# A change to a kernel

A Trainium2 kernel in raw Bass. Each change is traced through the code before it is run; then its result is given, and at the end why.

## The inputs

From the reference program:

~~~python
kernel_name = 'mk_adj_preln_d4_adj_r2_88bc3b'
~~~

The reference program's inputs, by name, type and shape:

~~~text
x: float32 [1354, 512]
adj: float32 [1354, 1354]
L1_gnn_adj_scaling_factor: float32 []
L1_gnn_weight: float32 [512, 512]
L1_gnn_wgt_alpha: float32 []
L1_gnn_act_alpha: float32 []
L1_gnn_act_alpha2: float32 []
L2_gnn_W1: float32 [512, 64]
L2_gnn_W2: float32 [64, 64]
L2_gnn_W3: float32 [512, 64]
L2_gnn_U1_0: float32 [512, 512]
L2_gnn_U1_1: float32 [512, 512]
L2_gnn_U2_0: float32 [512, 512]
L2_gnn_U2_1: float32 [512, 512]
L2_gnn_gamma: float32 [512]
L2_gnn_beta: float32 [512]
L3_gnn_W: float32 [8, 512, 64]
L3_gnn_a1: float32 [8, 64]
L3_gnn_a2: float32 [8, 64]
L3_gnn_W1: float32 [256, 512]
L3_gnn_b1: float32 [256]
L3_gnn_W2: float32 [128, 256]
L3_gnn_b2: float32 [128]
L3_gnn_W3: float32 [256, 128]
L3_gnn_b3: float32 [256]
L3_gnn_W4: float32 [512, 256]
L3_gnn_b4: float32 [512]
~~~

## The kernel

This version passes the check below. Parts that the changes do not touch are left out, as marked.

~~~python
import concourse.bass as bass
from concourse import mybir
F32 = mybir.dt.float32
BF16 = mybir.dt.bfloat16
ALU = mybir.AluOpType
ACT = mybir.ActivationFunctionType
AX_X = mybir.AxisListType.X
N, D, P = 1354, 512, 128
NT = -(-N // P)
NP = NT * P
DC = D // P
HEADS, HD, ATTN = 8, 64, 64
# ... lines 13 to 16 left out
LEAD_ROWS = ((range(0, 2), range(9, NT)),) * 2
OWN_ROWS = range(2, 9)
# ... lines 19 to 21 left out
EPS = 1e-5
EARLY = 7
FAR = -1.0e30
ALPHA = 0.2
def build(nc, ins, out, spill, rows_dram):
    sem_names = """
# ... lines 28 to 30 left out
        p2_added p3_product p3_added p4_product p4_added q_a q_b xi_ready xi_turned xi_copied
        sup_done sup_a sup_b sup_c q_ready q_staged logits nmax exp_done pt_turned pt_copied
        att_done ln_stats ln_affine ln_tile pads_ready h3_ready h3_turned h3_copied g0_done g1_done qk_done
# ... lines 34 to 47 stand in the diff
    def region(words):
        at[0] += words
        assert at[0] <= WORDS, at[0]
        return at[0] - words
    def view(off, words):
        return arena[:, off:off + words]
    def nodes(off):
        return view(off, NT * D).rearrange("p (t d) -> p t d", d=D)
    oF = [region(NT * D) for _ in range(4)]
    F = [nodes(o) for o in oF]
# ... lines 58 to 60 left out
    oU = region(4224) + 128
    scratch0 = view(oE + NT * N, N // 2).bitcast(BF16)
    U = view(oU, 2 * DC * D).rearrange("p (u c d) -> p u c d", u=2, c=DC)
    oST = region(2 * NP)
    ST = [view(oST + b * NP, NP) for b in range(2)]
    STk = [s.rearrange("p (k n) -> p k n", n=P) for s in ST]
    oPT = region(2 * NP)
    PT = [view(oPT + b * NP, NP) for b in range(2)]
    QKT = view(region(NP), NP)
    oXA = region(2 * D)
    XA = [view(oXA + b * D, D) for b in range(2)]
    oHT = region(2 * D)
    HT = [view(oHT + b * D, D) for b in range(2)]
    HTc = [h.rearrange("p (c n) -> p c n", n=P) for h in HT]
    ones = view(region(P), P)
    oL = region(3 * NT * HEADS)
# ... lines 77 to 89 stand in the diff
    OWN_SCRATCH = [ps[:, 1536:1536 + N], scratch0]
    ACT_SCRATCH = [view(oHT + 704 * i, N // 2).bitcast(BF16) for i in range(2)]
    bound, signs, base = deg, rsum, rad
    def bank(i, w=512):
        return ps[:, i * 512:i * 512 + w]
# ... lines 95 to 103 left out
    stats = view(oQS, 6 * NT).rearrange("p (t s) -> p t s", s=6)
# ... lines 105 to 107 left out
    q16 = view(oE + 11 * NP // 2, NT * D // 2).bitcast(BF16).rearrange("p (t d) -> p t d", d=D)
    mean_var = view(oQS + 80, 2 * NT).rearrange("p (t j) -> p t j", j=2)
    SPLIT_AT = (3, 5, 7)
# ... lines 111 to 131 stand in the diff
    BY_POOL = [k for k in range(NT) if k not in BY_VECTOR]
    HEAD_BANKS = 5
    low = ps[:, 5 * 512:5 * 512 + N]
    sums = QKT[:, 0:N]
    heads2 = view(oE + 4 * NP, N)
# ... lines 137 to 144 stand in the diff
    c1 = view(oC + 300, NT * HEADS).rearrange("p (t h) -> p t h", h=HEADS)
    c2 = view(oC + 400, NT * HEADS).rearrange("p (t h) -> p t h", h=HEADS)
    abc = view(oC + 500, NT * 16).rearrange("p (t j) -> p t j", j=16)
# ... lines 148 to 156 left out
    def tiles(body, after_two=None):
        def run(e):
            body(0, 0, 0)
            body(1, 1, 0)
            if after_two:
                after_two()
            with e.Fori(1, NT // 2) as p:
                body(2 * p, 0, p)
                body(2 * p + 1, 1, p)
            body(NT - 1, 0, NT // 2)
        return run
    def two_back(e, sem, t, base=0):
        if not isinstance(t, int) or t >= 2:
            e.wait_ge(sem, t + (base - 1))
# ... lines 171 to 176 stand in the diff
        return 2.0 ** -min(r + 1, ROUNDS)
    def col(c, t):
        return c[:, bass.ds(t, 1)]
    def end_stage(e, i):
        e.drain().then_inc(stage[i], 1)
        e.wait_ge(stage[i], 5)
    TURNED = ([58, 60, 86, 88, 91, 94], [58, 60, 87, 90, 92, 95])
# ... lines 184 to 186 left out
    G0_KEPT = [4, 6, 7, 9, 11, 12, 14, 16, 17, 19, 21]
    G1_KEPT = [5, 7, 8, 10, 12, 13, 15, 17, 18, 20, 21]
# ... lines 189 to 194 stand in the diff
    MOVES = TRIALS - PAIR
    block = nc.Block()
    with block:
        @block.sync
        def _(e):
            def at_block(t, b):
                e.dma_start(ST[b], ins["adjT_blocks"][bass.ds(t, 1), :, :].rearrange("o p n -> (o p) n")).then_inc(S[f"at{b}_in"], 16)
            def split_block(t):
                if t >= 2:
                    e.wait_ge(S["a_rest"], t - 1)
                e.dma_start(PT[t % 2], ins["adjT_blocks"][t:t + 1, :, :].rearrange("o p n -> (o p) n")).then_inc(S[f"row{t % 2}_in"], 16)
            def load_at_blocks(used, first=0):
                for t in range(first, NT):
                    two_back(e, S[used], t)
                    at_block(t, t % 2)
# ... lines 210 to 215 stand in the diff
                if t >= 2:
                    e.wait_ge(S["deg_done"], t - 1)
                    e.wait_ge(S["rsum_done"], t - 1)
                e.dma_start(ST[b], ins["adj_rows"][t * P:(t + 1) * P, :]).then_inc(S[f"row{b}_in"], 16)
                e.dma_start(PT[b], ins["adjT_rows"][t * P:(t + 1) * P, :]).then_inc(S[f"row{b}_in"], 16)
            e.dma_start(scal[:, 0:5], ins["scalars"]).then_inc(S["scal_in"], 16)
            e.dma_start(w_raw.rearrange("p (c d) -> p c d", d=D), ins["L1_gnn_weight"].rearrange("(c p) d -> p c d", p=P)).then_inc(S["w_in"], 16)
# ... lines 223 to 233 left out
            e.dma_start(U[:, 0], ins["L2_gnn_U1_0"].rearrange("(c p) d -> p c d", p=P)).then_inc(S["u_in"], 16)
            e.dma_start(U[:, 1], ins["L2_gnn_U1_1"].rearrange("(c p) d -> p c d", p=P)).then_inc(S["u_in"], 16)
            e.wait_ge(S["p1_product"], NT)
            at_block(0, 0)
# ... lines 238 to 244 stand in the diff
            e.wait_ge(S["g1_done"], NT)
            e.dma_start(U[:, 0], ins["L2_gnn_U2_0"].rearrange("(c p) d -> p c d", p=P)).then_inc(S["u_in"], 16)
            e.dma_start(U[:, 1], ins["L2_gnn_U2_1"].rearrange("(c p) d -> p c d", p=P)).then_inc(S["u_in"], 16)
            e.wait_ge(S["att_done"], NT)
            load_at_blocks("p4_product")
# ... lines 250 to 275 stand in the diff
            def load_ab(h, b):
                for i in range(2):
                    e.dma_start(AB[b][i], rows_dram[bass.ds(h + 8 + 8 * i, 1), 0:N].to_broadcast([P, N])).then_inc(S[f"ab{b}_in"], 16)
            load_ab(0, 0)
            load_ab(1, 1)
            end_stage(e, 10)
            def inverse_rows(pair):
                mine = rows_dram[2 * pair:2 * pair + 2, :]
                e.wait_ge(S["head_kept"], 12 * (pair + 1))
                for u in range(2):
                    e.dma_start(mine[u:u + 1, :], QKT[u * HD:u * HD + 1, :]).then_inc(S["sums_out"], 16)
                e.wait_ge(S["sums_out"], 48 * pair + 32)
                e.dma_start(by_node, mine.rearrange("u (p k) -> p u k", k=NT)).then_inc(S["sums_in"], 16)
# ... lines 289 to 293 left out
                for u in range(2):
                    e.dma_start(inv[u * HD:(u + 1) * HD, :], mine[u:u + 1, 0:N].to_broadcast([HD, N])).then_inc(S["inv_in"], 16)
# ... lines 296 to 304 left out
            e.dma_start(m4, ins["M4"].rearrange("(c p) m -> p c m", p=P)).then_inc(S["mlp_in"], 16)
            e.dma_start(b4b, ins["b4_b"]).then_inc(S["mlp_in"], 16)
            e.dma_start(bcols[:, 0:5], ins["bcols"]).then_inc(S["mlp_in"], 16)
# ... lines 308 to 312 left out
            e.dma_start(out[full * P:N, :], F[0][0:N - full * P, full, :]).then_inc(S["out_stored"], 16)
            e.wait_ge(S["out_stored"], 48)
        @block.gpsimd
        def _(e):
# ... lines 317 to 327 stand in the diff
                e.memset(QS[b][0:ATTN, :], 0.0).then_inc(S["pads_ready"], 1)
            ops = [0]
            def step(ins_):
                ops[0] += 1
                ins_.then_inc(S["ctl"], 1)
                e.wait_ge(S["ctl"], ops[0])
            for s in range(2):
                e.wait_ge(S["exp_done"], NT * (s + 1))
                for g, rows in enumerate(LEAD_ROWS[s]):
# ... lines 337 to 340 left out
                    for j in range(TRIALS):
                        c = slice(rows[j % PAIR], rows[j % PAIR] + 1)
                        n = TRIALS * (2 * s + g) + j
# ... lines 344 to 355 stand in the diff
                    e.wait_ge(S["t_ready"], h * len(BY_POOL) + (i + 1))
                    e.tensor_tensor(out=TP[k % 4], in0=TP[k % 4], in1=maskT[:, k, 0:N], op=ALU.add).then_inc(S["t_masked"], 1)
        @block.scalar
        def _(e):
            roots = [0]
            def root_of(width_, first=0):
                roots[0] += 1
                e.wait_ge(S["sqrt_in"], roots[0])
                e.activation(root[:, first:first + width_], rad[:, first:first + width_], ACT.Sqrt).then_inc(S["sqrt_out"], 1)
            e.wait_ge(S["w12_done"], 1)
            e.activation(WQK[:, :, 0:ATTN], ps[:, 7 * 512:7 * 512 + DC * ATTN].rearrange("p (c m) -> p c m", m=ATTN), ACT.Copy).then_inc(S["w12_kept"], 1)
            def norm_relu(ready, i):
                e.wait_ge(S["ln_affine"], i + 1)
# ... lines 369 to 463 left out
            def move(s, g, j):
                t = LEAD_ROWS[s][g][j % PAIR]
                e.wait_ge(S["verdict"], TRIALS * (2 * s + g) + j + 1)
                e.activation(mid[:, t:t + 1], ge[:, t:t + 1], ACT.Identity, scale=width(j // PAIR + 1),
                             bias=mid[:, t:t + 1]).then_inc(S["lead_moved"], 1)
# ... lines 469 to 481 left out
            def turned(s, t):
                e.wait_ge(S["pt_turned"], NT * s + t + 1)
                if s or t >= 2:
                    e.wait_ge(S["att_done"], NT * s + t - 1)
                e.activation(ST[t % 2], ps[:, 0:NP], ACT.Copy).then_inc(S["pt_copied"], 1)
# ... lines 487 to 495 left out
            def scores(t):
                e.wait_ge(S["qk2_done"], t + 1)
                e.activation(QKT[:, t * P:(t + 1) * P], bank(6 + t % 2, P), ACT.Copy).then_inc(S["qk2_kept"], 1)
# ... lines 499 to 526 left out
            def visit_second(slot):
                for t in range(NT):
                    if XU_KEPT[t] == slot:
                        keep_xu(t)
                    if G2_KEPT[t] == slot:
# ... lines 532 to 537 stand in the diff
            lead(0, 1, visit_first)
# ... lines 539 to 547 left out
            stage_q(1, 0, 0)
# ... lines 549 to 583 stand in the diff
            end_stage(e, 10)
            def head(h):
# ... lines 586 to 588 left out
                e.activation(WS[b][:, :, b * HD:(b + 1) * HD], Wh[:, :, h * HD:(h + 1) * HD], ACT.Copy).then_inc(S["wh_staged"], 1)
# ... lines 590 to 627 left out
        def _(e):
            chain = [0]
            roots = [0]
            def link(ins_):
                chain[0] += 1
                ins_.then_inc(S["link"], 1)
                e.wait_ge(S["link"], chain[0])
            def ts(out_, in_, s1, s2, op0, op1=None):
                if op1 is None:
                    return e.tensor_scalar(out_, in_, s1, None, op0)
                return e.tensor_scalar(out_, in_, s1, s2, op0, op1)
# ... lines 639 to 647 left out
            def layer_norm_stats(src):
                def body(t, b, p):
                    e.bn_stats(out=stats[:, t, :], in_=src[:, t, :]).then_inc(S["ln_stats"], 1)
                return body
            def layer_norm_columns(i):
                e.wait_ge(S["ln_stats"], NT * (i + 1))
                me, se, mo, so = (stats[:, :, j] for j in (1, 2, 4, 5))
                link(e.tensor_tensor(out=lt[0], in0=me, in1=mo, op=ALU.add))
                link(e.tensor_tensor(out=lt[1], in0=me, in1=mo, op=ALU.subtract))
                link(e.tensor_tensor(out=lt[1], in0=lt[1], in1=lt[1], op=ALU.mult))
                link(e.tensor_tensor(out=lt[2], in0=se, in1=so, op=ALU.add))
                link(ts(lt[2], lt[2], 1.0 / D, EPS, ALU.mult, ALU.add))
                e.scalar_tensor_tensor(out=rad, in0=lt[1], scalar=0.25, in1=lt[2], op0=ALU.mult, op1=ALU.add).then_inc(S["sqrt_in"], 1)
                inverse_root(NT, lna)
                e.scalar_tensor_tensor(out=lnb, in0=lt[0], scalar=-0.5, in1=lna, op0=ALU.mult, op1=ALU.mult).then_inc(S["ln_affine"], 1)
# ... lines 663 to 695 left out
                e.tensor_scalar(col(rad, t), col(deg, t), 1e-30, None, ALU.max).then_inc(S["sqrt_in"], 1)
# ... lines 697 to 828 left out
            def add_p3(t):
                e.wait_ge(S["p3_product"], t + 1)
                e.wait_ge(S["g0_kept"], t + 1)
                e.scalar_tensor_tensor(out=F[2][:, t, :], in0=bank(6 + t % 2), scalar=rinv[:, t:t + 1], in1=F[2][:, t, :],
                                       op0=ALU.mult, op1=ALU.add).then_inc(S["p3_added"], 1)
            def add_p4(t):
                e.wait_ge(S["p4_product"], t + 1)
                e.wait_ge(S["xu_kept"], t + 1)
                e.scalar_tensor_tensor(out=F[0][:, t, :], in0=bank(6 + t % 2), scalar=rinv[:, t:t + 1], in1=F[0][:, t, :],
                                       op0=ALU.mult, op1=ALU.add).then_inc(S["p4_added"], 1)
            def add_attention(t):
                e.wait_ge(S["att_done"], NT + t + 1)
                e.wait_ge(S["rk_ready"], NT + t + 1)
                e.scalar_tensor_tensor(out=F[0][:, t, :], in0=bank(6 + t % 2), scalar=rk[:, t:t + 1], in1=F[0][:, t, :],
# ... lines 843 to 848 stand in the diff
                    e.wait_ge(S["pt_turned"], n - 1)
                Et, Pt, sc = E[:, t, :], PT[b][:, 0:N], ps[:, 1536:1536 + N + 1]
                e.scalar_tensor_tensor(out=Pt, in0=Et, scalar=col(hi, t), in1=Et, op0=ALU.is_gt, op1=ALU.mult,
                                       accum_out=col(Fm, t)).then_inc(S["pick0"], 1)
                e.wait_ge(S["pick0"], n + 1)
                e.tensor_tensor(out=Rem[b], in0=col(tau, t), in1=col(Fm, t), op=ALU.subtract).then_inc(S["pick1"], 1)
                e.scalar_tensor_tensor(out=Et, in0=Et, scalar=col(lo, t), in1=Et, op0=in_bracket, op1=ALU.mult).then_inc(S["pick1"], 1)
                e.wait_ge(S["pick1"], 2 * n + 2)
                e.tensor_tensor_scan(sc[:, 1:N + 1], Et, Pt, 0.0, ALU.add, ALU.subtract).then_inc(S["pick2"], 1)
                e.wait_ge(S["pick2"], n + 1)
                e.scalar_tensor_tensor(out=Et, in0=sc[:, 0:N], scalar=Rem[b], in1=Et, op0=ALU.is_lt, op1=ALU.mult).then_inc(S["pick3"], 1)
                e.wait_ge(S["pick3"], n + 1)
                e.scalar_tensor_tensor(out=Pt, in0=Pt, scalar=1.0, in1=Et, op0=ALU.mult, op1=ALU.max,
                                       accum_out=col(kept, t)).then_inc(S["keep_ready"], 1)
                e.wait_ge(S["keep_ready"], n + 1)
                e.reciprocal(col(rk, t), col(kept, t)).then_inc(S["rk_ready"], 1)
            def select_rows(s, rows):
                link(e.memset(ps[:, 1536:1537], 0.0))
                for t in rows:
# ... lines 868 to 873 stand in the diff
                begin_own(OWN_ROWS)
                for r in range(ROUNDS):
# ... lines 876 to 879 left out
                    if r == FIRST_PICK - 1:
                        end_lead(s, 0)
                        for i, t in enumerate(LEAD_ROWS[s][0]):
                            select_rows(s, (t,))
# ... lines 884 to 946 stand in the diff
            link(e.tensor_tensor(out=c1, in0=Dm, in1=es, op=ALU.add))
            link(e.scalar_tensor_tensor(out=c2, in0=c1, scalar=ALPHA, in1=c1, op0=ALU.mult, op1=ALU.max))
            link(e.tensor_tensor(out=abc[:, :, 0:8], in0=es, in1=c2, op=ALU.subtract))
# ... lines 950 to 955 stand in the diff
                e.reciprocal(by_node, by_node).then_inc(S["inverses"], 1)
# ... lines 957 to 960 left out
            def divide_last(pair):
                e.wait_ge(S["head_kept"], 12 * (pair + 1))
                e.reciprocal(sums, sums).then_inc(S["inverses"], 1)
# ... lines 964 to 971 left out
            def elu(pair):
                e.wait_ge(S["ev_exp"], pair + 1)
                dst = encT[:, pair, 0:N]
                e.scalar_tensor_tensor(out=dst, in0=neg, scalar=-1.0, in1=heads2, op0=ALU.add, op1=ALU.max).then_inc(S["enc_ready"], 1)
            def head(h):
# ... lines 977 to 982 left out
                for k in range(NT):
# ... lines 984 to 986 left out
                    if k - 1 in BY_VECTOR:
                        n = BY_VECTOR.index(k - 1) + 1
                        e.wait_ge(S["t_own"], h * len(BY_VECTOR) + n)
                        T = TP[(k - 1) % 4]
# ... lines 991 to 1007 left out
        def _(e):
# ... lines 1009 to 1092 left out
            def project(acc, turned, weights):
                for c in range(DC):
                    last = e.matmul(acc, turned[:, c, :], weights[:, c, :], start=(c == 0), stop=(c == DC - 1))
                return last
            def turn(acc, tile):
                for c in range(DC):
                    last = e.transpose(acc[:, c * P:(c + 1) * P], tile[:, c * P:(c + 1) * P], ident)
                return last
# ... lines 1101 to 1130 left out
            def turn_pt(n, b):
                e.wait_ge(S["keep_ready"], n + 1)
                if n:
                    e.wait_ge(S["pt_copied"], n)
                for k in range(NT):
                    last = e.transpose(ps[:, k * P:(k + 1) * P], PT[b][:, k * P:(k + 1) * P], ident)
                last.then_inc(S["pt_turned"], 1)
            def turn_xa(t):
                e.wait_ge(S["xa_ready"], t + 1)
                turn(bank(6 + t % 2), XA[t % 2]).then_inc(S["xa_turned"], 1)
# ... lines 1141 to 1146 stand in the diff
                if t >= 2:
                    e.wait_ge(S["z_added" if s else "qk2_kept"], t - 1)
# ... lines 1149 to 1160 stand in the diff
            e.wait_ge(S["u_in"], 32)
            for t in range(NT):
# ... lines 1163 to 1166 left out
                project(bank((6, 0)[t % 2]), XT(t), U[:, 0]).then_inc(S["g0_done"], 1)
                if t >= 2:
                    e.wait_ge(S["g1_kept"], t - 1)
                project(bank((7, 1)[t % 2]), XT(t), U[:, 1]).then_inc(S["g1_done"], 1)
# ... lines 1171 to 1184 left out
            for t in range(NT):
# ... lines 1186 to 1195 left out
                project(bank(2), XT(t), U[:, 1]).then_inc(S["g2_done"], 1)
            e.wait_ge(S["p4_added"], NT)
            e.wait_ge(S["g2_kept"], NT)
# ... lines 1199 to 1220 stand in the diff
            last.then_inc(S["ab_turned"], 1)
            end_stage(e, 10)
# ... lines 1223 to 1266 left out
def kernel(**inputs):
# ... lines 1268 to 1272 left out
    adj = np.pad(g["adj"], ((0, NP - N), (0, NP - N)))
    adjT = np.ascontiguousarray(adj.T)
# ... lines 1275 to 1280 stand in the diff
        "adjT_rows": adjT,
        "adjT_blocks": np.ascontiguousarray(adjT.reshape(NT, P, NT, P).transpose(2, 1, 0, 3)).reshape(NT, P, NP),
# ... lines 1283 to 1285 left out
        "L2_gnn_W2": g["L2_gnn_W2"], "L2_gnn_W3": g["L2_gnn_W3"],
        "L2_gnn_U1_0": g["L2_gnn_U1_0"], "L2_gnn_U1_1": g["L2_gnn_U1_1"],
# ... lines 1288 to 1294 stand in the diff
        "bcols": np.ascontiguousarray(np.concatenate([g["L3_gnn_b1"].reshape(2, P), g["L3_gnn_b2"].reshape(1, P),
                                                      g["L3_gnn_b3"].reshape(2, P)]).T),
    }
    nc = bacc.Bacc("TRN2", target_bir_lowering=False, num_devices=1)
    ins = {n: nc.dram_tensor(n, a.shape, mb.dt.from_np(a.dtype), kind="ExternalInput").ap() for n, a in arrays.items()}
    out = nc.dram_tensor("out", [N, D], F32, kind="ExternalOutput").ap()
    spill = nc.dram_tensor("x_spill", [NP, D], F32, kind="Internal").ap()
    rows = nc.dram_tensor("score_rows", [24, NP], F32, kind="Internal").ap()
# ... lines 1303 to 1305 left out
~~~

## The check

Each version is built for the chip and then run in the instruction-level simulator with its race detector on. The run must end, and the outputs must be finite and agree with the reference within bounds. A version can fail by a data race, a semaphore race, a deadlock, NaN or inf, wrong values, a read of memory that it has not written, or a refusal by the build. The simulator fills memory that was never written with NaN and refuses most reads of bytes that still belong to an earlier tile.

## Change 1, to the kernel above

~~~diff
--- before.py
+++ after.py
@@ -34,14 +34,14 @@
         g0_kept g1_kept xa_ready xa_turned xa_copied xu_done xu_kept g2_done qk2_done qk2_kept
         search_e search_s own_mid ctl lead_mid verdict lead_moved tally act_sum rk_ready g2_kept
         z_added qk_kept u_in x_spilled pick0 pick1 pick2 pick3 keep_ready gam_in beta_in x_beta
-        y_ready y_a x3_ready x_back h4_ready h4_turned h4_copied wh_done wh_kept wh_prod scores_kept
+        x3_ready x_back h4_ready h4_turned h4_copied wh_done wh_kept wa_done wa_kept scores_done scores_kept mask_sign
         ed_turned ed_row wcat_in mask_done rows_out db0_in db1_in dmax_step dmax_kept ab_ready
         ab_turned ab_rows ab_out ab0_in ab1_in wh_staged low_ready t_ready t_own p_exp t_masked
         t_masked_own p_used h0_ready h1_ready head_kept sums_out sums_in inverses inv_in ev_b ev_c ev_exp enc_ready mlp_in
         o1_done o1_kept o2_done o2_kept o3_done o3_kept y4_done out_a out_ready out_stored
     """.split()
     S = {n: nc.alloc_semaphore(n) for n in sem_names}
-    stage = {i: nc.alloc_semaphore(f"stage{i}_ended") for i in (7, 8, 9, 10)}
+    stage = {i: nc.alloc_semaphore(f"stage{i}_ended") for i in (10,)}
     WORDS = 53208
     arena = nc.alloc_sbuf_tensor("arena", [P, WORDS], F32)
     at = [0]
@@ -77,13 +77,15 @@
     scratch1 = view(oHT + D, N // 2).bitcast(BF16)
     ident = view(region(P), P)
     identb = view(region(P // 2), P // 2).bitcast(BF16)
-    WQK = view(region(DC * P), DC * P).rearrange("p (c m) -> p c m", m=P)
+    oWQK = region(DC * P)
+    WQK = view(oWQK, DC * P).rearrange("p (c m) -> p c m", m=P)
     oQS = region(2 * P)
     QS = [view(oQS + b * P, P) for b in range(2)]
     scal = view(region(8), 8)
     cols = [view(region(NT), NT) for _ in range(18)]
     (deg, dinv, rsum, rinv, lna, lnb, rad, root, nmax, Zs, tau, lo, hi, Fm, mid, ge, kept, rk) = cols
     small = view(region(16), 16)
+    far = small[:, 15:16]
     Dst = [view(region(NT), NT) for _ in range(2)]
     Rem = [view(region(1), 1) for _ in range(2)]
     ps = nc.alloc_psum_tensor("ps", [P, 8 * 512], F32)
@@ -111,21 +113,24 @@
     BLOCKS_AT = (6, 8, 10)
     ROWS_IN = (192, 160)
     ROWS_AGAIN = (288, 240)
+    ROWS_LAST = (384, 320)
     mneg = view(oE, NT * NP // 2).bitcast(BF16).rearrange("p (t n) -> p t n", n=NP)
     maskT = view(oE + NT * NP // 2, NT * NP // 2).bitcast(BF16).rearrange("p (t n) -> p t n", n=NP)
-    gamma_b = view(oU + 3072, D)
-    beta_b = view(oU + 3584, D)
+    gamma_b = view(oU + 2048, D)
+    beta_b = view(oHT, D)
+    Wa = view(oU + 2560, DC * 16).rearrange("p (c j) -> p c j", j=16)
+    mask_raw = [QKT, view(oU + 2624, NP)]
+    WT = view(oF[2], DC * D).rearrange("p (q d) -> p q d", d=D)
+    a_heads = view(oF[2] + DC * D, 4 * DC).rearrange("p (q s u) -> p q s u", s=2, u=2)
     Wcat = view(oU, 2048).rearrange("p (c d) -> p c d", d=D)
-    a1b = view(oU + 2048, D)
-    a2b = view(oU + 2560, D)
-    Wh = F[1]
-    prod = [view(oU + 3072 + i * D, D) for i in range(2)]
-    encT = view(oF[2], DC * NP).rearrange("p (c n) -> p c n", n=NP)
+    Wh = F[2]
+    encT = view(oF[1], DC * NP).rearrange("p (c n) -> p c n", n=NP)
     AB = [[view(oF[3] + (2 * b + i) * NP, N) for i in range(2)] for b in range(2)]
     DB = [view(oF[3] + b * NP, N) for b in range(2)]
     WS = [view(oU + b * NP, NP).rearrange("p (k m) -> p k m", m=P) for b in range(2)]
-    oC = oF[2]
-    junk = [view(o + i * 704, N // 2).bitcast(BF16) for o, m in ((oST, 8), (oF[3] + 2 * NP, 4)) for i in range(m)]
+    oC = oF[3] + 3 * NP
+    junk = [view(o + i * 704, N // 2).bitcast(BF16) for o, m in ((oST, 4), (oF[3] + 2 * NP, 2), (oXA, 1), (oHT, 1), (oWQK, 1)) for i in range(m)]
+    junk.append(ps[:, 1536:1536 + N])
     TP = [view(o + b * NP, N) for o in (oST, oE) for b in range(2)]
     PP = [view(o + b * NP, N) for o in (oPT, oE + 2 * NP) for b in range(2)]
     BY_VECTOR = (3, 7)
@@ -137,8 +142,8 @@
     neg = view(oXA, N)
     inv = neg
     by_node = view(oXA + 1408, 2 * NT).rearrange("p (u k) -> p u k", u=2)
-    es = view(oC, NT * HEADS).rearrange("p (t h) -> p t h", h=HEADS)
-    ed = view(oL, NT * HEADS).rearrange("p (t h) -> p t h", h=HEADS)
+    both = view(oC, NT * 16).rearrange("p (t j) -> p t j", j=16)
+    es, ed = both[:, :, 0:HEADS], both[:, :, HEADS:16]
     ed8 = view(oL + 88, NT * HEADS).rearrange("p (t h) -> p t h", h=HEADS)
     ed2 = view(oL + 176, NT * HEADS).rearrange("p (t h) -> p t h", h=HEADS)
     Dm = view(oC + 200, NT * HEADS).rearrange("p (t h) -> p t h", h=HEADS)
@@ -171,6 +176,8 @@
     def ring_free(e, sem, h, k):
         if h * NT + k >= 4:
             e.wait_ge(sem, h * NT + k + 1 - (3 if k < 3 else 4))
+    def score_bank(t):
+        return ps[:, 1408 + 16 * (t % 2):1424 + 16 * (t % 2)]
     def head_bank(h, c):
         return bank((3 * h + c) % HEAD_BANKS)
     def width(r):
@@ -189,6 +196,8 @@
     XU_KEPT = [7, 12, 17, 22, 27, 32, 37, 42, 46, 51, 56]
     G2_KEPT = [8, 13, 18, 23, 28, 33, 38, 42, 47, 52, 57]
     TURN_LATER = (1,)
+    WA_KEPT = 70
+    LATE_TURNS = range(0, 4)
     P_ADDED = ([8, 9, 10, 11, 11, 12, 13, 14, 15], [2, 3, 4, 6, 7, 9, 11, 12, 14, 15])
     PAIR = 2
     TRIALS = ROUNDS * PAIR
@@ -210,6 +219,7 @@
             e.dma_start(w1t, ins["W1T"]).then_inc(S["attn_w_in"], 16)
             e.dma_start(w2, ins["L2_gnn_W2"]).then_inc(S["attn_w_in"], 16)
             e.dma_start(WQK[:, :, ATTN:], ins["L2_gnn_W3"].rearrange("(c p) m -> p c m", p=P)).then_inc(S["attn_w_in"], 16)
+            e.dma_start(beta_b, ins["beta_b"]).then_inc(S["beta_in"], 16)
             e.dma_start(F[0], ins["x"].rearrange("(t p) d -> p t d", p=P)).then_inc(S["x_in"], 16)
             for t in range(NT):
                 b = t % 2
@@ -238,7 +248,7 @@
             at_block(1, 1)
             for t in range(2 + len(BLOCKS_AT), NT):
                 split_block(t)
-            e.wait_ge(S["p2_added"], NT)
+            e.wait_ge(S["x_beta"], NT)
             e.dma_start(spill.rearrange("(t p) d -> p t d", p=P), F[0]).then_inc(S["x_spilled"], 16)
             load_at_blocks("p3_product", 2)
             e.wait_ge(S["g0_done"], NT)
@@ -250,26 +260,31 @@
             e.wait_ge(S["xu_done"], NT)
             e.wait_ge(S["g2_done"], NT)
             e.dma_start(gamma_b, ins["gamma_b"]).then_inc(S["gam_in"], 16)
-            e.dma_start(beta_b, ins["beta_b"]).then_inc(S["beta_in"], 16)
             e.dma_start(F[1], spill.rearrange("(t p) d -> p t d", p=P)).then_inc(S["x_back"], 16)
+            e.wait_ge(S["p4_product"], NT)
+            e.dma_start(WT, ins["WT"].rearrange("p (q d) -> p q d", d=D)).then_inc(S["wcat_in"], 16)
+            e.dma_start(a_heads, ins["a_heads"].rearrange("p (q s u) -> p q s u", s=2, u=2)).then_inc(S["wcat_in"], 16)
             e.dma_start(Wcat, ins["Wcat"].rearrange("(c p) m -> p c m", p=P)).then_inc(S["wcat_in"], 16)
-            e.dma_start(a1b, ins["a1_b"]).then_inc(S["wcat_in"], 16)
-            e.dma_start(a2b, ins["a2_b"]).then_inc(S["wcat_in"], 16)
-            end_stage(e, 7)
-            def mask_rows(t, b, p):
-                two_back(e, S["mask_done"], t)
-                e.dma_start(ST[b], ins["adj_rows"][bass.ds(t * P, P), :]).then_inc(S[f"row{b}_in"], 16)
-                e.dma_start(PT[b], ins["adjT_rows"][bass.ds(t * P, P), :]).then_inc(S[f"row{b}_in"], 16)
-            tiles(mask_rows, lambda: end_stage(e, 8))(e)
-            end_stage(e, 9)
+            for t in range(NT):
+                two_back(e, S["mask_sign"], t)
+                e.dma_start(mask_raw[t % 2], ins["adj_rows"][t * P:(t + 1) * P, :]).then_inc(S[f"row{t % 2}_in"], 16)
+            e.wait_ge(S["pt_turned"], 2 * NT)
+            def load_mask_t(t):
+                if t >= 2:
+                    e.wait_ge(S["mask_sign"], NT + t - 1)
+                e.dma_start(PT[t % 2], ins["adjT_rows"][t * P:(t + 1) * P, :]).then_inc(S[f"row{t % 2}_in"], 16)
+            load_mask_t(0)
+            load_mask_t(1)
+            e.wait_ge(S["ed_row"], 1)
             e.dma_start(rows_dram[0:8, :], QKT[0:8, :]).then_inc(S["rows_out"], 16)
             e.wait_ge(S["rows_out"], 16)
             for b in range(2):
                 e.dma_start(DB[b], rows_dram[b:b + 1, 0:N].to_broadcast([P, N])).then_inc(S[f"db{b}_in"], 16)
-            with e.Fori(1, HEADS // 2) as p:
-                for b in range(2):
-                    e.wait_ge(S["dmax_kept"], 2 * p + b - 1)
-                    e.dma_start(DB[b], rows_dram[bass.ds(2 * p + b, 1), 0:N].to_broadcast([P, N])).then_inc(S[f"db{b}_in"], 16)
+            for h in range(2, HEADS):
+                for t in range(2 + 4 * (h - 2), min(2 + 4 * (h - 1), NT)):
+                    load_mask_t(t)
+                e.wait_ge(S["dmax_kept"], h - 1)
+                e.dma_start(DB[h % 2], rows_dram[h:h + 1, 0:N].to_broadcast([P, N])).then_inc(S[f"db{h % 2}_in"], 16)
             e.wait_ge(S["ab_rows"], 1)
             e.dma_start(rows_dram[8:24, :], QKT[0:16, :]).then_inc(S["ab_out"], 16)
             e.wait_ge(S["ab_out"], 16)
@@ -317,11 +332,16 @@
             e.memset(ident, 0.0).then_inc(S["const_id0"], 1)
             e.memset(identb, 0.0).then_inc(S["const_id0"], 1)
             e.memset(ones, 1.0).then_inc(S["const_id0"], 1)
+            e.memset(far, FAR).then_inc(S["const_id0"], 1)
             e.wait_ge(S["const_id0"], 3)
             e.affine_select(out=ident, in_=ident, compare_op=ALU.not_equal, fill=1.0, base=0,
                             pattern=[[-1, P]], channel_multiplier=1).then_inc(S["const_ready"], 1)
             e.affine_select(out=identb, in_=identb, compare_op=ALU.not_equal, fill=1.0, base=0,
                             pattern=[[-1, P]], channel_multiplier=1).then_inc(S["const_ready"], 1)
+            e.wait_ge(S["beta_in"], 16)
+            for t in range(NT):
+                e.wait_ge(S["h3_ready"], t + 1)
+                e.tensor_tensor(out=F[0][:, t, :], in0=F[0][:, t, :], in1=beta_b, op=ALU.add).then_inc(S["x_beta"], 1)
             e.wait_ge(S["ln_tile"], 2 * NT)
             for b in range(2):
                 e.memset(PT[b][:, N:NP], 0.0).then_inc(S["pads_ready"], 1)
@@ -344,12 +364,7 @@
                         e.wait_ge(S["act_sum"], 2 * n + 1)
                         step(e.tensor_scalar(ge[:, c], signs[:, c], float(N), mid[:, c], ALU.add, ALU.mult))
                         e.tensor_scalar(Fm[:, c], ge[:, c], 0.5, tau[:, c], ALU.mult, ALU.add).then_inc(S["tally"], 1)
-            e.wait_ge(S["beta_in"], 16)
-            e.wait_ge(S["x_back"], 16)
-            for t in range(NT):
-                e.tensor_tensor(out=F[1][:, t, :], in0=F[1][:, t, :], in1=beta_b, op=ALU.add).then_inc(S["x_beta"], 1)
-            for i in (7, 8, 9, 10):
-                end_stage(e, i)
+            end_stage(e, 10)
             e.memset(encT[:, :, N:NP], 0.0)
             for h in range(HEADS):
                 for i, k in enumerate(BY_POOL):
@@ -532,6 +547,9 @@
                         keep_g2(t)
                 if slot in TURNED[1]:
                     turned(1, TURNED[1].index(slot))
+                if slot == WA_KEPT:
+                    e.wait_ge(S["wa_done"], 1)
+                    e.activation(Wa.rearrange("p c j -> p (c j)"), ps[:, 0:DC * 16], ACT.Copy).then_inc(S["wa_kept"], 1)
             stage_q(0, 0, 0)
             tiles(softmax(0))(e)
             lead(0, 0, visit_first)
@@ -549,35 +567,91 @@
             tiles(softmax(1))(e)
             lead(1, 0, visit_second)
             lead(1, 1, visit_second)
-            for t in range(len(TURNED[1]), NT):
-                turned(1, t)
-            end_stage(e, 7)
-            root_of(NT)
-            e.wait_ge(S["ln_affine"], 2)
-            def y_norm(t, b, p):
-                two_back(e, S["x3_ready"], t)
-                e.activation(XA[b], F[0][:, t, :], ACT.Identity, scale=col(lna, t), bias=col(lnb, t)).then_inc(S["y_ready"], 1)
-            tiles(y_norm)(e)
-            end_stage(e, 8)
-            root_of(NT)
-            e.wait_ge(S["ln_affine"], 3)
-            def h4(t, b):
-                two_back(e, S["h4_turned"], t)
-                e.activation(XA[b], F[0][:, t, :], ACT.Relu, scale=col(lna, t), bias=col(lnb, t)).then_inc(S["h4_ready"], 1)
-            def keep_wh(t, b, p):
+            def mask_signs(t):
+                e.wait_ge(S[f"row{t % 2}_in"], ROWS_AGAIN[t % 2] + 16 * (t // 2 + 1))
+                e.wait_ge(S["keep_ready"], NT + (704 * (t + 1) - 1) // N + 1)
+                e.activation(mneg[:, t, :], mask_raw[t % 2], ACT.Sign).then_inc(S["mask_sign"], 1)
+            def mask_far(t):
+                e.wait_ge(S["mask_sign"], t + 1)
+                e.activation(mneg[:, t, :], mneg[:, t, :], ACT.Identity, scale=-FAR, bias=far).then_inc(S["mask_done"], 1)
+            def mask_t_signs(t):
+                e.wait_ge(S[f"row{t % 2}_in"], ROWS_LAST[t % 2] + 16 * (t // 2 + 1))
+                e.wait_ge(S["keep_ready"], 2 * NT)
+                e.activation(maskT[:, t, :], PT[t % 2], ACT.Sign).then_inc(S["mask_sign"], 1)
+            def mask_t_far(t):
+                e.wait_ge(S["mask_sign"], NT + t + 1)
+                e.activation(maskT[:, t, :], maskT[:, t, :], ACT.Identity, scale=-FAR, bias=far).then_inc(S["mask_done"], 1)
+            def masks(first, last):
+                mask_signs(first)
+                for t in range(first + 1, last):
+                    mask_signs(t)
+                    mask_far(t - 1)
+                mask_far(last - 1)
+            def h4(group, first, last):
+                e.wait_ge(S["ln_affine"], group + 2)
+                for t in range(first, last):
+                    e.activation(F[1][:, t, :], F[0][:, t, :], ACT.Relu, scale=col(lna, t), bias=col(lnb, t)).then_inc(S["h4_ready"], 1)
+            def keep_h4(t):
                 e.wait_ge(S["h4_turned"], t + 1)
-                two_back(e, S["wh_done"], t)
-                e.activation(HT[b], bank(2 + b), ACT.Copy).then_inc(S["h4_copied"], 1)
-                if not isinstance(t, int) or t < NT - 1:
-                    h4(t + 1, 1 - b)
+                e.activation(F[1][:, t, :], bank(t % 2), ACT.Copy).then_inc(S["h4_copied"], 1)
+            def keep_scores(t):
+                e.wait_ge(S["scores_done"], t + 1)
+                e.activation(both[:, t, :], score_bank(t), ACT.Copy).then_inc(S["scores_kept"], 1)
+            def keep_wh(t):
                 e.wait_ge(S["wh_done"], t + 1)
-                e.activation(Wh[:, t, :], bank(b), ACT.Copy).then_inc(S["wh_kept"], 1)
-            h4(0, 0)
-            tiles(keep_wh)(e)
+                e.activation(Wh[:, t, :], bank(t % 2), ACT.Copy).then_inc(S["wh_kept"], 1)
+            masks(0, 4)
+            turned(1, 6)
+            root_of(4, 0)
+            masks(4, 7)
+            turned(1, 7)
+            masks(7, 10)
+            turned(1, 8)
+            root_of(4, 0)
+            root_of(3, 4)
+            masks(10, NT)
+            turned(1, 9)
+            h4(0, 0, 4)
+            keep_h4(0)
+            for t in LATE_TURNS[1:]:
+                keep_h4(t)
+                keep_scores(t - 1)
+            keep_scores(LATE_TURNS[-1])
+            turned(1, 10)
+            root_of(3, 4)
+            root_of(2, 7)
+            h4(1, 4, 7)
+            root_of(2, 7)
+            root_of(1, 9)
+            h4(2, 7, 9)
+            keep_h4(4)
+            keep_h4(5)
+            keep_scores(4)
+            keep_h4(6)
+            keep_scores(5)
+            root_of(1, 9)
+            keep_h4(7)
+            keep_scores(6)
+            root_of(1, 10)
+            h4(3, 9, 10)
+            keep_h4(8)
+            keep_scores(7)
+            keep_scores(8)
+            root_of(1, 10)
+            keep_h4(9)
+            keep_scores(9)
+            h4(4, 10, NT)
+            keep_h4(10)
+            keep_scores(10)
             e.wait_ge(S["ed_turned"], 1)
-            e.activation(QKT[0:8, :], ps[0:8, 4 * 512:4 * 512 + NP], ACT.Copy).then_inc(S["ed_row"], 1)
-            e.wait_ge(S["ed_row"], 1)
-            end_stage(e, 9)
+            e.activation(QKT[0:8, :], ps[0:8, 1536:1536 + NP], ACT.Copy).then_inc(S["ed_row"], 1)
+            mask_t_signs(0)
+            for t in range(1, NT):
+                mask_t_signs(t)
+                keep_wh(t - 1)
+                mask_t_far(t - 1)
+            keep_wh(NT - 1)
+            mask_t_far(NT - 1)
             e.wait_ge(S["ab_turned"], 1)
             e.wait_ge(S["rows_out"], 16)
             e.activation(QKT[0:16, :], ps[0:16, 0:NP], ACT.Copy).then_inc(S["ab_rows"], 1)
@@ -843,6 +917,46 @@
                                        op0=ALU.mult, op1=ALU.add).then_inc(S["z_added"], 1)
                 e.wait_ge(S["z_added"], t + 1)
                 layer_norm_stats(F[0])(t, t % 2, 0)
+            def mark(ins_):
+                chain[0] += 1
+                ins_.then_inc(S["link"], 1)
+            def variances(first, last):
+                for t in range(first, last):
+                    mark(e.bn_aggr(out=mean_var[:, t, :], in_=stats[:, t, :]))
+                e.wait_ge(S["link"], chain[0])
+                ts(rad[:, first:last], mean_var[:, first:last, 1], 0.25, 0.25 * EPS, ALU.mult, ALU.add).then_inc(S["sqrt_in"], 1)
+            def inverse_deviations(first, last):
+                r, q, dst = root[:, first:last], rad[:, first:last], lna[:, first:last]
+                roots[0] += 1
+                e.wait_ge(S["sqrt_out"], roots[0])
+                link(e.reciprocal(dst, r))
+                link(e.tensor_tensor(out=dst, in0=dst, in1=q, op=ALU.mult))
+                link(e.tensor_tensor(out=dst, in0=dst, in1=r, op=ALU.add))
+                link(e.reciprocal(dst, dst))
+            def y_begin(first, last):
+                e.wait_ge(S["ln_stats"], NT + last)
+                variances(first, last)
+            def y_end(first, last):
+                inverse_deviations(first, last)
+                e.wait_ge(S["gam_in"], 16)
+                for t in range(first, last):
+                    mark(e.scalar_tensor_tensor(out=F[0][:, t, :], in0=F[0][:, t, :], scalar=mean_var[:, t, 0:1], in1=gamma_b,
+                                                op0=ALU.subtract, op1=ALU.mult))
+                e.wait_ge(S["link"], chain[0])
+                e.wait_ge(S["x_back"], 16)
+                for t in range(first, last):
+                    e.scalar_tensor_tensor(out=F[0][:, t, :], in0=F[0][:, t, :], scalar=col(lna, t), in1=F[1][:, t, :],
+                                           op0=ALU.mult, op1=ALU.add).then_inc(S["x3_ready"], 1)
+            def x3_begin(first, last):
+                e.wait_ge(S["x3_ready"], last)
+                for t in range(first, last):
+                    mark(e.bn_stats(out=stats[:, t, :], in_=F[0][:, t, :]))
+                e.wait_ge(S["link"], chain[0])
+                variances(first, last)
+            def x3_end(first, last):
+                inverse_deviations(first, last)
+                e.scalar_tensor_tensor(out=lnb[:, first:last], in0=mean_var[:, first:last, 0], scalar=-1.0, in1=lna[:, first:last],
+                                       op0=ALU.mult, op1=ALU.mult).then_inc(S["ln_affine"], 1)
             def select(s, t, b, in_bracket):
                 n = NT * s + t
                 if n >= 2:
@@ -868,6 +982,17 @@
                     select(s, t, t % 2, ALU.is_ge if t in LEAD_ROWS[s][0] or t in LEAD_ROWS[s][1] else ALU.is_gt)
                     if s and t >= 2:
                         add_attention(t - 2)
+            def at_6():
+                y_begin(0, 4)
+            def at_7():
+                y_end(0, 4)
+            def at_8():
+                x3_begin(0, 4)
+                y_begin(4, 7)
+            def at_9():
+                x3_end(0, 4)
+                y_end(4, 7)
+            FINISH_Y = {6: at_6, 7: at_7, 8: at_8, 9: at_9}
             for s, add_p in enumerate((add_p3, add_p4)):
                 tiles(row_max(s))(e)
                 e.wait_ge(S["exp_done"], NT * (s + 1))
@@ -884,63 +1009,47 @@
                             if i >= 2 + len(P_ADDED[s]) - NT:
                                 add_p(NT - 2 + i)
                 end_own(OWN_ROWS)
-                select_rows(s, OWN_ROWS)
+                for t in OWN_ROWS:
+                    select_rows(s, (t,))
+                    if s and t in FINISH_Y:
+                        FINISH_Y[t]()
                 end_lead(s, 1)
-                select_rows(s, LEAD_ROWS[s][1])
-            add_attention(NT - 2)
-            add_attention(NT - 1)
-            end_stage(e, 7)
-            layer_norm_columns(1)
-            e.wait_ge(S["gam_in"], 16)
-            def finish_y(t, b, p):
-                e.wait_ge(S["y_ready"], t + 1)
-                e.tensor_tensor(out=XA[b], in0=XA[b], in1=gamma_b, op=ALU.mult).then_inc(S["y_a"], 1)
-                e.wait_ge(S["y_a"], t + 1)
-                e.wait_ge(S["x_beta"], t + 1)
-                e.tensor_tensor(out=F[0][:, t, :], in0=XA[b], in1=F[1][:, t, :], op=ALU.add).then_inc(S["x3_ready"], 1)
-                e.wait_ge(S["x3_ready"], t + 1)
-                layer_norm_stats(F[0])(t, b, p)
-            tiles(finish_y)(e)
-            end_stage(e, 8)
-            layer_norm_columns(2)
-            e.wait_ge(S["wcat_in"], 48)
-            def scores(t, b, p):
-                e.wait_ge(S["wh_kept"], t + 1)
-                if not isinstance(t, int) or t >= 1:
-                    e.wait_ge(S["scores_kept"], 2 * t)
-                for i, ab in enumerate((a1b, a2b)):
-                    e.tensor_tensor(out=prod[i], in0=Wh[:, t, :], in1=ab, op=ALU.mult).then_inc(S["wh_prod"], 1)
-                for i, dst in enumerate((es[:, t, :], ed[:, t, :])):
-                    e.wait_ge(S["wh_prod"], 2 * t + i + 1)
-                    e.tensor_reduce(out=dst, in_=prod[i].rearrange("p (h d) -> p h d", d=HD), op=ALU.add, axis=AX_X).then_inc(S["scores_kept"], 1)
-                e.wait_ge(S[f"row{b}_in"], 32 * (p + 1) + ROWS_AGAIN[b])
-                ts(mneg[:, t, :], ST[b], 0.0, FAR, ALU.is_le, ALU.mult)
-                ts(maskT[:, t, :], PT[b], 0.0, FAR, ALU.is_le, ALU.mult).then_inc(S["mask_done"], 1)
-            tiles(scores)(e)
-            e.wait_ge(S["scores_kept"], 2 * NT)
-            e.wait_ge(S["wh_done"], NT)
-            for b in range(2):
-                link(e.memset(WS[b][:, :, (1 - b) * HD:(2 - b) * HD], 1.0))
-            end_stage(e, 9)
-            def dmax(b):
+                for t in LEAD_ROWS[s][1]:
+                    select_rows(s, (t,))
+                    if s and t in FINISH_Y:
+                        FINISH_Y[t]()
+            x3_begin(4, 7)
+            y_begin(7, 9)
+            x3_end(4, 7)
+            y_end(7, 9)
+            x3_begin(7, 9)
+            add_attention(9)
+            y_begin(9, 10)
+            x3_end(7, 9)
+            y_end(9, 10)
+            x3_begin(9, 10)
+            add_attention(10)
+            y_begin(10, NT)
+            x3_end(9, 10)
+            y_end(10, NT)
+            x3_begin(10, NT)
+            x3_end(10, NT)
+            def dmax(b, h):
                 for t in range(NT):
-                    e.tensor_tensor_reduce(out=junk[t], in0=DB[b], in1=mneg[:, t, 0:N], scale=1.0, scalar=4 * FAR,
+                    if isinstance(h, int) and h == 0:
+                        e.wait_ge(S["mask_done"], t + 1)
+                    if t >= len(junk):
+                        e.wait_ge(S["dmax_step"], NT * h + (t - len(junk) + 1))
+                    e.tensor_tensor_reduce(out=junk[t % len(junk)], in0=DB[b], in1=mneg[:, t, 0:N], scale=1.0, scalar=4 * FAR,
                                            op0=ALU.add, op1=ALU.max, accum_out=Dst[b][:, t:t + 1]).then_inc(S["dmax_step"], 1)
             def keep_dmax(h, b):
                 e.wait_ge(S["dmax_step"], NT * (h + 1))
-                e.tensor_copy(Dm[:, :, bass.ds(h, 1)].rearrange("p t o -> p (t o)"), Dst[b]).then_inc(S["dmax_kept"], 1)
-            e.wait_ge(S["db0_in"], 16)
-            dmax(0)
-            with e.Fori(1, HEADS // 2) as p:
-                e.wait_ge(S["db1_in"], 16 * p)
-                keep_dmax(2 * p - 2, 0)
-                dmax(1)
-                e.wait_ge(S["db0_in"], 16 * p + 16)
-                keep_dmax(2 * p - 1, 1)
-                dmax(0)
-            e.wait_ge(S["db1_in"], 16 * (HEADS // 2))
-            keep_dmax(HEADS - 2, 0)
-            dmax(1)
+                e.tensor_copy(Dm[:, :, h], Dst[b]).then_inc(S["dmax_kept"], 1)
+            for h in range(HEADS):
+                e.wait_ge(S[f"db{h % 2}_in"], 16 * (h // 2 + 1))
+                if h:
+                    keep_dmax(h - 1, (h - 1) % 2)
+                dmax(h % 2, h)
             keep_dmax(HEADS - 1, 1)
             e.wait_ge(S["dmax_kept"], HEADS)
             link(e.scalar_tensor_tensor(out=Dm, in0=Dm, scalar=0.5 * FAR, in1=Dm, op0=ALU.is_gt, op1=ALU.mult))
@@ -950,6 +1059,9 @@
             link(e.scalar_tensor_tensor(out=abc[:, :, 8:16], in0=es, scalar=ALPHA, in1=c2, op0=ALU.mult, op1=ALU.subtract))
             link(ts(ed8, ed, 1.0 - ALPHA, None, ALU.mult))
             ts(ed2, ed, ALPHA, None, ALU.mult).then_inc(S["ab_ready"], 1)
+            e.wait_ge(S["wh_done"], NT)
+            for b in range(2):
+                link(e.memset(WS[b][:, :, (1 - b) * HD:(2 - b) * HD], 1.0))
             end_stage(e, 10)
             def invert(pair):
                 e.wait_ge(S["sums_in"], 16 * (pair + 1))
@@ -1141,6 +1253,34 @@
             def project_qk(t):
                 e.wait_ge(S["xa_copied"], t + 1)
                 project(bank(6 + t % 2, P), WQK, XT(t)).then_inc(S["qk2_done"], 1)
+            def project_scores():
+                e.wait_ge(S["wcat_in"], 48)
+                e.wait_ge(S["pt_copied"], NT + 2)
+                for c in range(DC):
+                    weights = ps[:, 16 * c:16 * c + 16].rearrange("p (s h) -> p s h", s=2)
+                    for q in range(4):
+                        last = e.matmul(weights[:, :, 2 * q:2 * q + 2], WT[:, q, c * P:(c + 1) * P], a_heads[:, q], start=True, stop=True)
+                last.then_inc(S["wa_done"], 1)
+                e.wait_ge(S["wa_kept"], 1)
+            def turn_h4(t):
+                e.wait_ge(S["h4_ready"], t + 1)
+                two_back(e, S["h4_copied"], t)
+                turn(bank(t % 2), F[1][:, t, :]).then_inc(S["h4_turned"], 1)
+            def h4T(t):
+                return F[1][:, t, :].rearrange("p (c n) -> p c n", n=P)
+            def score(t):
+                e.wait_ge(S["h4_copied"], t + 1)
+                two_back(e, S["scores_kept"], t)
+                project(score_bank(t), h4T(t), Wa).then_inc(S["scores_done"], 1)
+            def score_tiles(rows):
+                for t in rows:
+                    turn_h4(t)
+                    if t > rows[0]:
+                        score(t - 1)
+                score(rows[-1])
+            def turn_ed(t):
+                e.wait_ge(S["scores_kept"], t + 1)
+                return e.transpose(ps[0:8, 1536 + t * P:1536 + (t + 1) * P], ed[:, t, :], ident)
             def attention(s, t):
                 n, b = NT * s + t, t % 2
                 e.wait_ge(S["pt_copied"], n + 1)
@@ -1149,12 +1289,18 @@
                 for k in range(NT):
                     if s == 0 and t and k == 3:
                         turn_xa(t - 1)
+                    if s and k == 6 and t == NT - 2:
+                        score_tiles(LATE_TURNS)
+                    if s and k == 6 and t == NT - 2:
+                        e.wait_ge(S["h4_copied"], len(LATE_TURNS))
                     if k == 6 and t < NT - 1 and t not in TURN_LATER:
                         turn_pt(n + 1, 1 - b)
                     if s == 0 and t and k == 9:
                         project_qk(t - 1)
                     last = e.matmul(bank(6 + b), STk[b][:, k, :], (F[1], F[3])[s][:, k, :], start=(k == 0), stop=(k == NT - 1))
                 last.then_inc(S["att_done"], 1)
+                if s and t in TURN_LATER:
+                    project_scores()
                 if t in TURN_LATER:
                     turn_pt(n + 1, 1 - b)
             tiles(logits(0))(e)
@@ -1199,22 +1345,19 @@
             turn_pt(NT, 0)
             for t in range(NT):
                 attention(1, t)
-            end_stage(e, 7)
-            end_stage(e, 8)
-            e.wait_ge(S["wcat_in"], 48)
-            def wh(t, b, p):
-                e.wait_ge(S["h4_ready"], t + 1)
-                two_back(e, S["h4_copied"], t)
-                turn(bank(2 + b), XA[b]).then_inc(S["h4_turned"], 1)
-                e.wait_ge(S["h4_copied"], t + 1)
+            for t in range(LATE_TURNS[-1] + 1, NT):
+                turn_h4(t)
+                if t - 1 not in LATE_TURNS:
+                    score(t - 1)
+            e.wait_ge(S["keep_ready"], 2 * NT)
+            for t in range(NT - 1):
+                turn_ed(t)
+            score(NT - 1)
+            turn_ed(NT - 1).then_inc(S["ed_turned"], 1)
+            for t in range(NT):
                 two_back(e, S["wh_kept"], t)
-                project(bank(b), HTc[b], Wcat).then_inc(S["wh_done"], 1)
-            tiles(wh)(e)
-            e.wait_ge(S["scores_kept"], 2 * NT)
-            for t in range(NT):
-                last = e.transpose(ps[0:8, 4 * 512 + t * P:4 * 512 + (t + 1) * P], ed[:, t, :], ident)
-            last.then_inc(S["ed_turned"], 1)
-            end_stage(e, 9)
+                project(bank(t % 2), h4T(t), Wcat).then_inc(S["wh_done"], 1)
+            e.wait_ge(S["wh_kept"], NT)
             e.wait_ge(S["ab_ready"], 1)
             for t in range(NT):
                 last = e.transpose(ps[0:16, t * P:(t + 1) * P], abc[:, t, :], ident)
@@ -1275,6 +1418,10 @@
     broad = lambda v: np.ascontiguousarray(np.broadcast_to(v.reshape(1, -1), (P, v.size)))
     scalars = np.stack([g["L1_gnn_adj_scaling_factor"], g["L1_gnn_wgt_alpha"], g["L1_gnn_act_alpha"],
                         g["L1_gnn_act_alpha2"], g["L1_gnn_act_alpha2"]])
+    a_heads = np.zeros((2, HD, 4, 2, 2), np.float32)
+    for i, a in enumerate((g["L3_gnn_a1"], g["L3_gnn_a2"])):
+        for u in range(2):
+            a_heads[u, :, :, i, u] = a.reshape(4, 2, HD)[:, u].T
     arrays = {
         "x": np.pad(g["x"], ((0, NP - N), (0, 0))),
         "adj_rows": adj,
@@ -1288,7 +1435,8 @@
         "L2_gnn_U2_0": g["L2_gnn_U2_0"], "L2_gnn_U2_1": g["L2_gnn_U2_1"],
         "gamma_b": broad(g["L2_gnn_gamma"]), "beta_b": broad(g["L2_gnn_beta"]),
         "Wcat": np.ascontiguousarray(g["L3_gnn_W"].transpose(1, 0, 2)).reshape(D, HEADS * HD),
-        "a1_b": broad(g["L3_gnn_a1"]), "a2_b": broad(g["L3_gnn_a2"]),
+        "WT": np.ascontiguousarray(g["L3_gnn_W"].reshape(4, 2, D, HD).transpose(1, 3, 0, 2)).reshape(P, 4 * D),
+        "a_heads": a_heads.reshape(P, 16),
         "M1": np.ascontiguousarray(g["L3_gnn_W1"].T), "M2": np.ascontiguousarray(g["L3_gnn_W2"].T),
         "M3": np.ascontiguousarray(g["L3_gnn_W3"].T), "M4": np.ascontiguousarray(g["L3_gnn_W4"].T),
         "b4_b": broad(g["L3_gnn_b4"]),
~~~

### Trace

1. The hunks in order.
 - Semaphores: `wa_done`, `scores_done`, `mask_sign` and others are added, and `stage` keeps only 10.
 - Views: `far`, `beta_b` at `oHT`, `Wa`, `mask_raw`, `WT`/`a_heads` in `oF[2]`, `Wh = F[2]`, `encT` in `oF[1]`, `oC = oF[3] + 3 * NP`, a new `junk` list, and `both` at `oC`, holding `es` and `ed`.
 - `score_bank` is ps words 1408 to 1440.
 - Sync: beta is loaded early, the spill waits on `x_beta`, and new loads bring `WT`, `a_heads`, `mask_raw` and the adjT rows.
 - Pool: `memset(far)`, and the beta add into `F[0]`.
 - Scalar: masks, `h4`, `keep_h4`, `keep_scores`, `keep_wh`, without stages 7 to 9.
 - Vector: grouped layer norms during the second selection, and an unrolled dmax.
 - Tensor: `project_scores`, `score_tiles`, `turn_ed`, and new hooks inside `attention`.
 - Host: `WT` and `a_heads` replace `a1_b` and `a2_b`.

2. Counts on the row semaphores. `ROWS_AGAIN` is (288, 240). Six even adj tiles of 16 give 384 and five odd ones give 320, which is `ROWS_LAST`. Load t=2 waits `mask_sign` >= 1, so tile 0 has been read. adjT load t=2 waits NT + 1 = 12, and the last, t=10, waits 20, which is the sign of adjT tile 8. Each wait covers one outstanding load per semaphore, so these close.

3. Space in `oU` (4096 words). `Wcat` takes 0 to 2048, `gamma_b` 2048 to 2560, `Wa` 2560 to 2624, `mask_raw[1]` 2624 to 4032. No two overlap. `WS` (0 to 2816) is memset only after `wait_ge(S["wh_done"], NT)`, and dmax has already waited for every adjacency mask, so its raw tiles are consumed.

4. `far` is a fourth increment on `const_id0`, while the Pool waits for 3. Can the wait be met without `ones`? The increments come from one FIFO engine in the order ident, identb, ones, far, so 3 means the first three. `mask_far` on Scalar does not wait for `far` by name. It runs long after later Pool work in the same queue, such as the `tally` updates. The printed lines give no reason to expect it unwritten; how the detector treats that chain is not shown.

5. `beta_b` shares `HT[0]`. Whether the h3 transposes are copied into `HT` stands in left-out lines, so this stays undecided.

6. `WT` lands in `F[2]` after `p4_product` reaches NT. `project_scores` reads it after `wcat_in` 48 (three loads of 16). `keep_wh` overwrites `F[2]` only after `wh_done`, and those matmuls follow `project_scores` on the tensor queue. This holds. `encT` in `F[1]` receives its pads after stage 10, when all `h4T` reads are over.

7. In-place h4: `h4` writes `F[1][:, t, :]` after `ln_affine`, which follows the `x3_ready` adds that read that tile. `turn_h4` reads after `h4_ready`, and `keep_h4` rewrites after `h4_turned`. This is an ordered chain.

8. Where does `both` live? `oC` is `oF[3]` + 3 * 1408 = `oF[3]` + 4224. A tile of `F[3]` is 512 words, so 4224 is tile 8, column 128. `both[:, t, :]` takes 16 words: t=0 is columns 128 to 144 of `F[3][:, 8, :]`, t=2 is 160 to 176, t=3 is 176 to 192. The writer is Scalar: `e.activation(both[:, t, :], score_bank(t), ACT.Copy)`.

9. Is `F[3]` still live then? The second attention multiplies by `(F[1], F[3])[s][:, k, :]`, so with s=1 the moving operand is `F[3]`, k = 0 to 10, for every t up to 10. `LATE_TURNS` is 0 to 3, and `score_tiles` runs inside attention(1, 9) at k == 6. The k = 8 matmul of that tile, and all of attention(1, 10), come afterwards.

10. Running `score_tiles` by hand: turn 0, turn 1, score 0, turn 2, score 1, turn 3, score 2, score 3. `score(2)` waits `scores_kept` >= 1 and `score(3)` waits >= 2. So `both[0]` and `both[1]` are certainly written before the k = 8 matmul, which then multiplies by scores instead of values. For `both[2]` and `both[3]`, PE next waits only `h4_copied` >= 4. Scalar's order is `keep_h4(3)`, `keep_scores(2)`, `keep_scores(3)`, so the fourth `h4_copied` precedes those two writes.

11. Does another wait on the PE close that? `turn_pt(21, ...)` waits `keep_ready` 22 and `pt_copied` 21. The latter comes from `turned(1, 9)`, which Scalar runs before `h4(0, 0, 4)`. `keep_ready` comes from Vector, where select of row 10 depends on no `scores_kept`. Thus the k = 8 read of `F[3]` and Scalar's writes of `both[2]` and `both[3]` are unordered. Attention(1, 10) waits `pt_copied` 22, from `turned(1, 10)` after those writes, so there the order exists but the values are already overwritten.

12. The same gap in PSUM. `score_bank` words 1408 to 1440 lie in bank 2 (1024 to 1535). After `h4_copied` 4, `turn_pt(21)` transposes into ps 0 to 1408, whose k = 8, 9, 10 slices are in bank 2. Scalar may still be reading `score_bank(0)` and `score_bank(1)` for tiles 2 and 3. The Trainium skill's PSUM page says a TensorE write and a ScalarE read in one bank and quadrant collide even at disjoint columns, and must be guarded by bank. The printed waits have no `scores_kept` guard here.

13. Could a deadlock come first? PE at attention(1, 9), k = 6 waits for `h4` tiles 0 to 3, which need `x3_end(0, 4)`, run by `at_9` after select of row 9. That select calls `add_attention(7)`, needing `att_done` for tile 7, already past. Scalar's `turned(1, 9)` precedes `h4(0, 0, 4)` and needs `pt_turned` 21, issued in attention 8. The wait for row 10's `keep_ready` needs `add_attention(8)`, already finished. No cycle appears.

14. The other new places: `len(junk)` is 4+2+1+1+1+1 = 10, so t=10 reuses slot 0 after waiting `dmax_step` NT*h + 1, which closes. Junk in `oF[3]` reaches at most 2 * NP + 704 + 677, below `oC`. `load_ab(1, 1)` later covers `oC`, but only after `ab_out`, when `abc` has been transposed.

15. Weighing: the score columns are placed in a region the second attention is still reading. Two of the four writes are unordered with the k = 8 matmul, and bank 2 has a matching unguarded read and write. Wrong values in rows of tiles 9 and 10 would follow too, but the race detector is expected to report the unordered accesses first. The forecast is a data race.

Verdict before the run: it fails with a data race (chance of passing: 6 in 100).

### Result

The version failed with a data race.

~~~text
PsumBankConflict: PSUM bank conflict (core 0): Activation READ(ps) and the earlier PE WRITE(ps) both use PSUM bank 2, partitions 0-31, and nothing orders them: the earlier instruction is PE instruction #1885 and engine Activation is only synchronized with PE instructions through #1877.
Prior Instruction I-9857 :  PE Matmult out=[dt.float32@ps_set+1424:[[4096, 128], [1, 16]]] in=[dt.float32@arena_set+40752:[[53208, 128], [1, 16]], dt.float32@arena_set+6528:[[53208, 128], [1, 128]]] start_tensor_calc=False stop_tensor_calc=True tile_size=(128, 128) tile_position=(0, 0)  update:S[scores_done]++1
Current Instruction I-3987 : ACT Activation wait:S[scores_done]>=1 out=[dt.float32@arena_set+21120:[[53208, 128], [1, 16]]] in=[dt.float32@ps_set+1408:[[4096, 128], [1, 16]], 0, 1, 0] func=ActivationFunctionType.Copy  update:S[scores_kept]++1
~~~

## Trying a fix

Step 12 saw bank 2 unguarded, but against `turn_pt(21)`. The message pairs the last PE matmul of `score(1)`, writing ps+1424, with Scalar's `keep_scores(0)`, reading ps+1408. Both `score_bank` slots lie in bank 2 (words 1024 to 1535), and `two_back` gives `score(1)` no wait. Banks 0, 1, 3 to 7 are busy, so each score must wait for the previous copy, and `turn_pt(21)` for all four.

Two more faults stand behind it. Steps 8 to 11: `both` (arena+21120) overwrites the live `F[3][:, 8, :]`; words 704 to 880 past `oXA` lie beyond the `junk` tile there and are likely idle. Deadlock: `turn_h4(10)` needs `h4(4, 10, NT)`, which Scalar queues after `keep_scores(9)`, while PE issues `score(9)` after `turn_h4(10)`.

~~~diff
--- before.py
+++ after.py
@@ -143,5 +143,5 @@
     inv = neg
     by_node = view(oXA + 1408, 2 * NT).rearrange("p (u k) -> p u k", u=2)
-    both = view(oC, NT * 16).rearrange("p (t j) -> p t j", j=16)
+    both = view(oXA + 704, NT * 16).rearrange("p (t j) -> p t j", j=16)
     es, ed = both[:, :, 0:HEADS], both[:, :, HEADS:16]
     ed8 = view(oL + 88, NT * HEADS).rearrange("p (t h) -> p t h", h=HEADS)
@@ -640,6 +640,6 @@
             root_of(1, 10)
             keep_h4(9)
+            h4(4, 10, NT)
             keep_scores(9)
-            h4(4, 10, NT)
             keep_h4(10)
             keep_scores(10)
@@ -1271,5 +1271,6 @@
             def score(t):
                 e.wait_ge(S["h4_copied"], t + 1)
-                two_back(e, S["scores_kept"], t)
+                if t:
+                    e.wait_ge(S["scores_kept"], t)
                 project(score_bank(t), h4T(t), Wa).then_inc(S["scores_done"], 1)
             def score_tiles(rows):
@@ -1293,5 +1294,5 @@
                         score_tiles(LATE_TURNS)
                     if s and k == 6 and t == NT - 2:
-                        e.wait_ge(S["h4_copied"], len(LATE_TURNS))
+                        e.wait_ge(S["scores_kept"], len(LATE_TURNS))
                     if k == 6 and t < NT - 1 and t not in TURN_LATER:
                         turn_pt(n + 1, 1 - b)
~~~

Each score now follows the copy of the one before, and Scalar's order puts that copy before anything the waiting score feeds, so no new cycle appears. `turn_pt(21)` starts only after the fourth copy. `both` needs 176 words, and 704 + 176 = 880 stays within the 1024 of `oXA`. `h4(4, 10, NT)` depends on Vector's last norm, not on `keep_scores(9)`. The main risks are an unprinted use of that part of `oXA` and a later fault not yet reached. Chance of passing: 76 in 100.

The patched version produced NaN or inf.

~~~text
NonfiniteError: arena has 54 nonfinite elements, 1.9176136363636365%
~~~

### A second try, on top of the first

The first try's three faults no longer show; a further one does that they hid. The message names 54 bad values in 2816, if 1.9176% is their share. `by_node` has 128 * 22 = 2816 elements, and 54 is `NP` - `N`, the padding of one row.

`inverse_rows` stores `QKT[0]` and `QKT[64]` over all `NP` columns, but `sums` covers only 0 to `N`. Row 0 is padded by the copy into `QKT[0:16, :]`. The change made `QKT` also `mask_raw[0]`, so row 64 keeps the zero padding that `np.pad` gave the last `adj_rows` tile. `e.reciprocal(by_node, by_node)` then makes infinities.

The repair gives `QKT[HD:P, N:NP]` finite nonzero values before stage 10. Vector has waited there for every adjacency mask, and partitions 64 up avoid the rows being copied out.

~~~diff
--- before.py
+++ after.py
@@ -1063,4 +1063,5 @@
             for b in range(2):
                 link(e.memset(WS[b][:, :, (1 - b) * HD:(2 - b) * HD], 1.0))
+            link(e.memset(QKT[HD:P, N:NP], 1.0))
             end_stage(e, 10)
             def invert(pair):
~~~

With ones in the padding, the reciprocal of row 64 is finite, and the reloads into `inv` take only columns 0 to `N`, so the ones reach no result. The `mask_done` waits order the memset after Scalar's reads, and stage 10 orders it before the heads. Row 0 needs nothing, as the count covers a single row. What remains is a fault in the later heads or wrong values, which no run has yet reached. Chance of passing: 84 in 100.

The patched version passed the check.

The pass shows the bank, padding and order faults gone. The patch cures them; it was not run on a chip. It gives up the overlap of a score with the copy before it, so the second `score_bank` offset, still used in turn, is no longer needed. No run tested the move of `both`, a guess at left-out uses of `oXA`, or the `h4` swap alone. "each score must wait for the previous copy" is too strong: several scores may precede one copy.

## Why change 1 failed

The Trainium skill's PSUM page decides it: guard by bank and quadrant, not by address. On a chip `score(1)`'s write and `keep_scores(0)`'s read raise `PSUM_COLLISION` (status 1004) when they overlap in time. Before the change Vector reduced each tile's scores in SBUF, so they did not first land in PSUM.

The rule of the NaN fault: a buffer reused for part of its width keeps its last user's bytes in the rest. `QKT` was not `mask_raw[0]` before, so no adjacency zeros stood under the reciprocal.

The trace in hindsight. The reported pair was missed: step 15 put the `F[3]` overwrite first. Step 12 had the right bank and rule, but not the next tile's `score`.

False, step 13: "row 10's `keep_ready` needs `add_attention(8)`". In `select_rows`, `select` of row 10 comes before `add_attention(8)`; the last such call ahead of it is `add_attention(7)`. "No cycle appears" is false too: by the code, `turn_h4(10)` and `keep_scores(9)` wait on each other, though no run got that far unpatched.

The overwrite of steps 8 to 11 stands in the code and no run reported it; the patched version moves `both` to `oXA + 704`. The `turn_pt` pair of step 12 is closed there by the `scores_kept` wait. No step followed the padding of `QKT` under `mask_raw[0]`. Step 5 rested on left-out lines.

To carry over. When two small PSUM tiles alternate by column offset, check whether both lie in one 2 KiB bank and share a quadrant: a two-back wait by itself then leaves TensorE's next write unordered with ScalarE's or VectorE's read of the previous tile.
